# A change to a kernel

A Trainium2 kernel in raw Bass for eight cores. Each change is traced through the code before it is run; then its result is given, and at the end why.

## The inputs

From the reference program:

~~~python
kernel_name = 'mk_seq_postln_d1_jaxref_1024_6e1247'
def setup_inputs(seed: int = 0):
    np.random.seed(seed)
    _w = jnp.asarray
    def _L0_attn_setup():
        import jax, jax.numpy as jnp
        import numpy as np
        B, L, D = (4, 2048, 1024)
        S = 4096
        DV = 1024
        key = jax.random.key(seed)
        k1, k2, k3 = jax.random.split(key, 3)
        return {'inputs': jax.random.normal(k1, (B, L, D), dtype=jnp.float32), 'key_param_tokens': jax.random.normal(k2, (S, D), dtype=jnp.float32), 'value_param_tokens': jax.random.normal(k3, (S, DV), dtype=jnp.float32)}
    _L0_attn_in = _L0_attn_setup()
    def _L0_ffn_setup():
        import jax, jax.numpy as jnp
        import numpy as np
        B, S, D_MODEL, D_HIDDEN = (4, 2048, 1024, 4096)
        def act_quant(x):
            scale = 127.0 / jnp.clip(jnp.max(jnp.abs(x), axis=-1, keepdims=True), 1e-05)
            return jnp.clip(jnp.round(x * scale), -128, 127) / scale
        def weight_quant(w):
            scale = 1.0 / jnp.clip(jnp.mean(jnp.abs(w)), 1e-05)
            return jnp.clip(jnp.round(w * scale), -1, 1) / scale
        def bit_linear(x, w):
            xq = x + jax.lax.stop_gradient(act_quant(x) - x)
            wq = w + jax.lax.stop_gradient(weight_quant(w) - w)
            return jnp.einsum('bsd,hd->bsh', xq, wq)
        def depthwise_conv1d(x_bcl, w, b):
            y = jax.lax.conv_general_dilated(x_bcl, w, window_strides=(1,), padding=[(1, 1)], dimension_numbers=('NCH', 'OIH', 'NCH'), feature_group_count=x_bcl.shape[1])
            return y + b[None, :, None]
        key = jax.random.key(seed)
        ks = jax.random.split(key, 5)
        lim1 = 1.0 / np.sqrt(D_MODEL)
        lim2 = 1.0 / np.sqrt(D_HIDDEN)
        limc = 1.0 / np.sqrt(3.0)
        return {'x': jax.random.normal(ks[0], (B, S, D_MODEL), dtype=jnp.float32), 'w1': jax.random.uniform(ks[1], (D_HIDDEN, D_MODEL), jnp.float32, -lim1, lim1), 'conv_w': jax.random.uniform(ks[2], (D_HIDDEN, 1, 3), jnp.float32, -limc, limc), 'conv_b': jax.random.uniform(ks[3], (D_HIDDEN,), jnp.float32, -limc, limc), 'w2': jax.random.uniform(ks[4], (D_MODEL, D_HIDDEN), jnp.float32, -lim2, lim2)}
    _L0_ffn_in = _L0_ffn_setup()
    _d = {
        "L0_attn_inputs": _L0_attn_in["inputs"],
        "L0_attn_key_param_tokens": _L0_attn_in["key_param_tokens"],
        "L0_attn_value_param_tokens": _L0_attn_in["value_param_tokens"],
        "L0_ffn_w1": _L0_ffn_in["w1"],
        "L0_ffn_conv_w": _L0_ffn_in["conv_w"],
        "L0_ffn_conv_b": _L0_ffn_in["conv_b"],
        "L0_ffn_w2": _L0_ffn_in["w2"],
    }
    _x0 = _d["L0_attn_inputs"]
    _d["L0_attn_inputs"] = jax.random.normal(jax.random.fold_in(jax.random.key(seed), 1), (16, 2048, 1024), dtype=_x0.dtype)
    del _x0
    return _d
~~~

## The kernel

This version passes the check below. Parts that the changes do not touch are left out, as marked.

~~~python
import contextlib
import numpy as np
import concourse.bass as bass
import concourse.mybir as mybir
from concourse.ap import AP
from concourse.bass_utils import run_bass_kernel_spmd
F32 = mybir.dt.float32
BF16 = mybir.dt.bfloat16
I32 = mybir.dt.int32
I16 = mybir.dt.int16
I8 = mybir.dt.int8
F8 = mybir.dt.float8e4
# ... lines 13 to 17 left out
def W(*items):
    out = []
    for it in items:
        if it is None:
            continue
        if isinstance(it, tuple) and it and all(
                sub is None or isinstance(sub, tuple) for sub in it):
            for sub in it:
                if sub is not None and sub[1] > 0:
                    out.append(sub)
            continue
        s, v = it
        if v > 0:
            out.append((s, v))
    return tuple(out)
TRUNCATE_AT = None
class Sched:
# ... lines 35 to 43 left out
    def cur(self, sem):
        return (sem, self.cnt.get(sem, 0))
# ... lines 46 to 56 left out
    def barrier(self):
        f = W(*[(s, v) for s, v in self.cnt.items()])
        for e in ENGINES:
            self.streams[e].append((f, None, None, self.seq))
        self.seq += 1
# ... lines 62 to 85 left out
def build_core(D=1024, S=4096, H=4096, L=2048, Bc=2):
    TA = 512
    T = Bc * L
    d8, s32, h32 = D // 128, S // 128, H // 128
    nA = T // TA
    nT = TA // 128
    nW = T // TA
    nWq = L // TA
    sqrtS = float(np.float32(np.sqrt(S)))
    ndh = max(1, D // 512)
    dw = D // ndh
    nbn = max(1, D // 512)
    UW = 512
    NWT = 4
    nKc, nVc = 16, 16
    kc_w = S // nKc
# ... lines 102 to 106 left out
    xT_in = nc.dram_tensor("xT", [nA, 128, d8 * TA], F32, kind="ExternalInput").ap()
    kT_in = nc.dram_tensor("kT", [nKc, 128, d8 * kc_w], F32, kind="ExternalInput").ap()
    v_in = nc.dram_tensor("v", [128, s32 * D], F32, kind="ExternalInput").ap()
    w1T_in = nc.dram_tensor("w1T", [D, H], F32, kind="ExternalInput").ap()
    w2T_in = nc.dram_tensor("w2T", [H, D], F32, kind="ExternalInput").ap()
    cwb_in = nc.dram_tensor("cwb", [H, 4], F32, kind="ExternalInput").ap()
    out_hbm = nc.dram_tensor("out", [T, D], F32, kind="ExternalOutput").ap()
    y_sc = nc.dram_tensor("y_sc", [T, D], F32, kind="Internal").ap()
    yqT_sc = nc.dram_tensor("yqT_sc", [D, T], BF16, kind="Internal").ap()
    w1T_sc = nc.dram_tensor("w1T_sc", [D, H], F8, kind="Internal").ap()
# ... lines 117 to 123 stand in the diff
                 + [f"qs{i}" for i in range(2)] + [f"ql{i}" for i in range(2)]
                 + [f"qo{i}" for i in range(2)])
    sems = {s: outer.enter_context(nc.semaphore(s)) for s in sem_names}
    sc = Sched()
    O = sc.op
    pA = outer.enter_context(nc.psum_tensor("pA", [128, 2048], F32))
    pB = outer.enter_context(nc.psum_tensor("pB", [128, 1536], F32))
    pC = pB[:, 1024:1536]
    pDf = outer.enter_context(nc.psum_tensor("pD", [128, 512], F32))
    pD = pDf.bitcast(BF16)
    identb = sbuf("identb", [128, 128], BF16)
    identf = sbuf("identf", [128, 128], F32)
    ones_c = sbuf("ones_c", [128, 1], F32)
    ones_sq = sbuf("ones_sq", [128, 128], F32)
    ry_all = sbuf("ry_all", [128, T // 128], F32)
    R1 = sbuf("R1", [128, 16384], F32)
    R2 = sbuf("R2", [128, 16384], F32)
    R3 = sbuf("R3", [128, 8192], F32)
    mhalf = sbuf("mhalf", [128, 4], F32)
    cwb_sb = sbuf("cwb_sb", [128, h32 * 4], F32)
    wtot = sbuf("wtot", [128, 2], F32)
    wsc = sbuf("wsc", [128, 2], F32)
    mwv = sbuf("mwv", [128, 2], F32)
    m2s_col = sbuf("m2s_col", [128, 1], F32)
    def ident_init(g, buf):
# ... lines 149 to 182 stand in the diff
            W(last["xT"]), "qxT", 16)
    last = {k: None for k in ("xT", "mm1", "pC", "pD", "acc", "rl2", "y", "yqT", "ry", "mm2")}
    pA_free = [None] * 4
    pB_free = [None] * 2
    sq_free = [None] * 2
# ... lines 188 to 193 stand in the diff
        k_ok.append(O("gpsimd", lambda g, c=c: g.dma_start(
            out=KT[:, d8 * kc_w * c:d8 * kc_w * (c + 1)], in_=kT_in[c]),
            (), f"qk{c}", 16))
    O("gpsimd", lambda g: g.memset(identb[:], 0.0), (), "gp")
    O("gpsimd", lambda g: ident_init(g, identb), W(sc.cur("gp")), "gp")
    O("gpsimd", lambda g: g.memset(identf[:], 0.0), (), "gp")
    O("gpsimd", lambda g: ident_init(g, identf), W(sc.cur("gp")), "gp")
    for buf, val in ((ones_c, 1.0), (ones_sq, 1.0), (mhalf, -0.5)):
        O("gpsimd", lambda g, b=buf, v=val: g.memset(b[:], v), (), "gp")
    consts_ok = sc.cur("gp")
# ... lines 204 to 211 left out
    cwb_ok = sc.cur("qc")
# ... lines 213 to 221 left out
    wst = {"ld": 0, "n": 0, "free": [None] * NWT, "qfree": [None] * 2, "scale_ok": None}
    w_ld = {}
    def issue_wload():
# ... lines 225 to 228 left out
        src, _, r, cc, _ = units[u % nU]
# ... lines 230 to 265 left out
    def tern_unit(u):
        b, qb = u % NWT, u % 2
        _, dst, r, cc, col = units[u - nU]
# ... lines 269 to 279 left out
    means = list(range(nU))
    terns = list(range(nU, 2 * nU))
    def wstep(n, on_act=False):
        for _ in range(n):
            if means:
                mean_unit(means.pop(0), on_act)
                if not means:
                    mean_finalize()
            elif terns:
                tern_unit(terns.pop(0))
    def emit_yq(n, q_ok):
        b = n % 2
        for j in range(d8):
            O("tensor", lambda t, j=j, b=b: t.transpose(
                pD[:, 128 * j:128 * (j + 1)],
                yqb[b][:, 128 * j:128 * (j + 1)], identb[:]),
                W(q_ok, last["pD"], consts_ok) if j == 0 else (),
                "pe" if j == d8 - 1 else None)
        yqb_free[b] = sc.cur("pe")
        O("vector", lambda v, b=b: v.tensor_copy(yqT_sb[:], pD[:]),
          W(sc.cur("pe"), yqTs_free[0]), "ve")
        last["pD"] = sc.cur("ve")
        yqTs_free[0] = O("gpsimd", lambda s, n=n, b=b: s.dma_start(
# ... lines 303 to 309 stand in the diff
    for _ in range(NWT):
        issue_wload()
    def kcol(ss, j):
        return d8 * kc_w * (128 * ss // kc_w) + kc_w * j + (128 * ss) % kc_w
    pend_yq = []
    later = []
    def ln1(n, tt, zb, ps, banks, mm_ok, rl2_ok):
        t = {}
        def evac():
# ... lines 319 to 329 left out
        def aggr():
# ... lines 331 to 333 left out
            t["mv"] = sc.cur("ve")
            t["rstd"] = O("gpsimd", lambda g: g.tensor_tensor(
                rstd[:], ve1[:], mhalf[:, 0:1], ALU.pow),
                W(sc.cur("ve"), consts_ok), "gp")
        def norm():
            O("vector", lambda v: v.tensor_scalar(
                z[zb][:], z[zb][:], mv[:, 0:1], rstd[:], ALU.subtract, ALU.mult),
                W(t["rstd"], t["z"], t["mv"]), "ve")
            t["y"] = sc.cur("ve")
# ... lines 343 to 348 stand in the diff
        def scales():
            O("vector", lambda v: v.tensor_scalar(am[:, 0:1], am[:, 0:1], 1e-5, None, ALU.max),
              W(sc.cur("ve")), "ve")
            am_ok = sc.cur("ve")
            O("vector", lambda v: v.reciprocal(am[:, 1:2], am[:, 0:1]), W(am_ok), "ve")
            O("vector", lambda v: v.tensor_scalar(
                ry_all[:, n:n + 1], am[:, 0:1], 1.0 / 127.0, None, ALU.mult),
                W(am_ok), "ve")
            O("vector", lambda v: v.tensor_scalar(am[:, 1:2], am[:, 1:2], 127.0, None, ALU.mult),
# ... lines 358 to 374 left out
    def row_norms():
        for c in range(nT):
            O("tensor", lambda t, c=c: t.matmul(
                pC[:, c:c + 1], acc[:, 128 * c:128 * (c + 1)], ones_c[:],
                start=True, stop=True),
                W(acc_ok, last["pC"], consts_ok) if c == 0 else (),
                "pe" if c == nT - 1 else None)
        last["acc"] = sc.cur("pe")
        O("vector", lambda v: v.tensor_scalar(
            rl2a[:], pC[:, 0:nT], 1.0 / S, None, ALU.mult),
            W(sc.cur("pe"), last["rl2"]), "ve")
        last["pC"] = sc.cur("ve")
        last["rl2"] = O("gpsimd", lambda g: g.tensor_tensor(
# ... lines 388 to 644 stand in the diff
        hb, cb2 = c % 3, c % 3
        O("scalar", lambda s: s.activation(
            ca[cb2][:], htr[hb][:, 0:TA], AF.Identity,
            scale=cwb_sb[:, 4 * c:4 * c + 1], bias=cwb_sb[:, 4 * c + 3:4 * c + 4]),
            W(D1_tok[c], cwb_ok, ca_free[cb2]), "ac")
        a1 = sc.cur("ac")
        if all_vector(c):
            return a1, a1
        O("scalar", lambda s: s.activation(
# ... lines 654 to 662 left out
    def add_taps(c, a1, a2):
        hb, cb2 = c % 3, c % 3
# ... lines 665 to 676 left out
        htr_free[hb] = (d2, a2)
# ... lines 678 to 684 left out
    silu_tok = {}
    def silu(w, c0, nc_):
        edge = hc[:].rearrange("p (c t e) -> p c t e", e=2, t=TA)[
            :, c0 // 2:(c0 + nc_) // 2, 0:TA:TA - 1, :]
        eng, sem = ("vector", "ve") if all_vector(c0 + nc_ - 1) else ("gpsimd", "gp")
        e_ok = O(eng, lambda g: g.tensor_tensor(
            edge, corr_w[:, w, c0 // 2:(c0 + nc_) // 2, :, :], edge, ALU.add),
            W(add_tok[c0 + nc_ - 2], add_tok[c0 + nc_ - 1], hl_ok[c0 + nc_ - 1]), sem)
        silu_tok[c0 + nc_] = O("scalar", lambda s: s.activation(
            hc[:, TA * c0:TA * (c0 + nc_)], hc[:, TA * c0:TA * (c0 + nc_)], AF.Silu),
            W(e_ok), "ac")
    def part_max(c0, nc_, t0, t1, dst):
# ... lines 697 to 703 stand in the diff
    def finals_b(w, red_ok):
# ... lines 705 to 716 stand in the diff
        O("vector", lambda v: v.reciprocal(s24[:], am4[:]), W(am_ok), "ve")
# ... lines 718 to 730 stand in the diff
        hw = TA // 2
        o = hw * half
        src = hcp[:, NG // 2 * g:NG // 2 * (g + 1), :, o:o + hw]
        dst = hq[:].rearrange("p (c t) -> p c t", c=h32)[:, NG * g:NG * (g + 1), o:o + hw]
        O("vector", lambda v, k=k, src=src, o=o: v.tensor_tensor(
            qi[k][:].rearrange("p (c e t) -> p c e t", c=NG // 2, e=2), src,
            pDf[:, o:o + hw].unsqueeze(1).unsqueeze(1).to_broadcast([128, NG // 2, 2, hw]),
            ALU.mult),
            W(s2_ok[w], qi_free[k]), "ve")
        d5 = sc.cur("ve")
# ... lines 741 to 747 stand in the diff
        hq_ok[(w, half, g)] = qi_free[k]
    due = []
    def mm4(w, tt, k):
        pr = tt % 2
        half = tt // 2
        for h in range(ndh):
            O("tensor", lambda t, k=k, h=h, tt=tt, pr=pr: t.matmul(
                pA[:, 1024 * pr + 512 * h:1024 * pr + 512 * (h + 1)],
# ... lines 756 to 763 stand in the diff
                fr[f"hq{half}"] = sc.cur("pe")
            due.extend(ln2(w, tt, sc.cur("pe")))
    def ln2(w, tt, mm_ok):
        n = nT * w + tt
        pr, yb = tt % 2, n % 2
        t = {}
        def evac():
# ... lines 771 to 777 stand in the diff
                O("vector", lambda v, bb=bb: v.bn_stats(
                    bst[:, 6 * bb:6 * (bb + 1)], yw[yb][:, 512 * bb:512 * (bb + 1)]),
                    W(ev), "ve")
        def aggr():
            O("vector", lambda v: v.bn_aggr(mvb[:], bst[:]), W(sc.cur("ve")), "ve")
            t["mv"] = sc.cur("ve")
            O("vector", lambda v: v.tensor_scalar(veb[:], mvb[:, 1:2], 1e-5, None, ALU.add),
              W(t["mv"]), "ve")
            t["rs"] = O("gpsimd", lambda g: g.tensor_tensor(
                rsb[:], veb[:], mhalf[:, 0:1], ALU.pow), W(sc.cur("ve"), fr["rsb"]), "gp")
        def norm():
# ... lines 789 to 796 left out
                out=out_hbm[128 * n:128 * (n + 1), :], in_=yw[yb][:]), W(o_ok), f"qo{yb}", 16)
            if n + 2 < nW * nT:
                load_y(n + 2)
        return [evac, stats, aggr, norm]
    def step_due(n=1):
        for _ in range(n):
            if due:
                due.pop(0)()
    def take(mm, n):
# ... lines 806 to 811 stand in the diff
        if w + 1 == nW:
            take(mm, 8)
            for g in halves:
                quant(w, 1, g)
                take(mm, 8)
                step_due()
            while mm:
                take(mm, 8)
                step_due()
# ... lines 821 to 831 stand in the diff
            m3(w1, c)
            if len(prev) == 2:
                add_taps(*prev.pop(0))
# ... lines 835 to 853 stand in the diff
        add_taps(*prev.pop(0))
        silu(w1, 30, 2)
        if w1 + 1 < nW:
            load_window(w1 + 1)
        step_due()
        part_max(24, 4, 0, TA, pm)
        join_max()
        take(mm, 20)
# ... lines 862 to 868 left out
        d_ok = finals_b(w1, max_ok)
# ... lines 870 to 892 left out
def kernel(L0_attn_inputs, L0_attn_key_param_tokens, L0_attn_value_param_tokens,
# ... lines 894 to 897 left out
    w1 = np.asarray(L0_ffn_w1, dtype=np.float32)
    w2 = np.asarray(L0_ffn_w2, dtype=np.float32)
    S, D = k.shape
# ... lines 901 to 908 left out
    B, L, D = x.shape
# ... lines 910 to 925 left out
~~~

## The check

Each version is built for the chip and then run in the instruction-level simulator with its race detector on. The run must end, and the outputs must be finite and agree with the reference within bounds. A version can fail by a data race, a semaphore race, a deadlock, NaN or inf, wrong values, a read of memory that it has not written, or a refusal by the build. The simulator fills memory that was never written with NaN and refuses most reads of bytes that still belong to an earlier tile. The race detector takes semaphore waits and drains, with what follows from them, as order. Queue order serves between TensorE's matmuls and transposes, except in the row-tile case below; on another engine it does not order a compute instruction's write after an earlier compute instruction's read, whatever the distance. It also counts as data races, when nothing orders them, two engines on one PSUM bank and 32-partition quadrant, reads included; two matmuls from different row tiles of one tiling mode into one bank and quadrant; and two Pool instructions in which different Q7 cores both read or both write the same 16 partitions, the cores being counted from each operand's start partition. A wait on an engine's compute instruction covers its earlier compute instructions. Most reads of SBUF or PSUM bytes last written under another tensor's name are refused, padding included.

## Change 1, to the kernel above

~~~diff
--- before.py
+++ after.py
@@ -117,7 +117,7 @@
     w2T_sc = nc.dram_tensor("w2T_sc", [H, D], F8, kind="Internal").ap()
     outer = contextlib.ExitStack()
     sbuf = lambda name, shape, dt=F32: outer.enter_context(nc.sbuf_tensor(name, shape, dt))
-    sem_names = (["pe", "ve", "ac", "gp", "qc", "qxT", "qw1", "qw2", "qt", "qh"]
+    sem_names = (["pe", "ve", "ac", "gp", "qc", "qxT", "qw1", "qw1b", "qw2", "qt", "qh"]
                  + [f"qk{i}" for i in range(nKc)] + [f"qv{i}" for i in range(nVc)]
                  + [f"qx{i}" for i in range(3)] + [f"qy{i}" for i in range(3)]
                  + [f"qq{i}" for i in range(2)] + [f"qg{i}" for i in range(NWT)]
@@ -149,34 +149,61 @@
         return g.affine_select(out=buf[:], in_=buf[:], compare_op=ALU.not_equal,
                                fill=1.0, base=0, pattern=[[-1, 128]],
                                channel_multiplier=1)
-    pa = contextlib.ExitStack()
-    asb = lambda name, shape, dt=F32: pa.enter_context(nc.sbuf_tensor(name, shape, dt))
     KT = R1.bitcast(BF16)
     W8 = R1.bitcast(F8)
     W1T = W8[:, 0:d8 * H]
     W2T = W8[:, d8 * H:d8 * H + h32 * D]
     V_sb = R2.bitcast(BF16)
     g_sb = R3.bitcast(BF16)
-    xT_sb = asb("xT_sb", [128, d8 * TA], BF16)
-    z = [asb(f"z{i}", [128, D], F32) for i in range(3)]
-    qtmp = asb("qtmp", [128, D // 2], F32)
-    yqb = [asb(f"yqb{i}", [128, D], BF16) for i in range(2)]
-    yqT_sb = asb("yqT_sb", [128, D], BF16)
-    sq = [asb(f"sq{i}", [128, TA], F32) for i in range(2)]
-    acc = asb("acc", [128, TA], F32)
-    wtmp = [asb(f"wtmp{i}", [128, UW], F32) for i in range(NWT)]
-    wqi = asb("wqi", [128, UW], I16)
-    wqb = [asb(f"wqb{i}", [128, UW], F8) for i in range(2)]
     nU1 = (d8 * H) // UW
     nU2 = (h32 * D) // UW
-    wsum = asb("wsum", [128, nU1 + nU2], F32)
-    rl2 = asb("rl2", [128, nT], F32)
-    rl2a = asb("rl2a", [128, nT], F32)
-    bnst = asb("bnst", [128, nbn * 6], F32)
-    mv = asb("mv", [128, 2], F32)
-    ve1 = asb("ve1", [128, 1], F32)
-    rstd = asb("rstd", [128, 1], F32)
-    am = asb("am", [128, 2], F32)
+    nH = 2 * (nW - 1)
+    xT_sb = sbuf("xT_sb", [128, d8 * TA], BF16)
+    X = sbuf("X", [128, 4224], F32)
+    Z = sbuf("Z", [128, 5120], F32)
+    Xh, X8 = X.bitcast(I16), X.bitcast(F8)
+    Zb, Z8 = Z.bitcast(BF16), Z.bitcast(I8)
+    sq = [X[:, TA * i:TA * (i + 1)] for i in range(2)]
+    acc = X[:, 1024:1536]
+    wtmp = [X[:, 1536 + UW * i:1536 + UW * (i + 1)] for i in range(NWT)]
+    wqi = Xh[:, 2 * 3584:2 * 3584 + UW]
+    wqb = [X8[:, 4 * 3840 + UW * i:4 * 3840 + UW * (i + 1)] for i in range(2)]
+    wsum = X[:, 4096:4096 + nU1 + nU2]
+    z = [Z[:, D * i:D * (i + 1)] for i in range(3)]
+    qtmp = Z[:, 3072:3584]
+    yqb = [Zb[:, 2 * 3584 + D * i:2 * 3584 + D * (i + 1)] for i in range(2)]
+    yqT_sb = Zb[:, 2 * 4608:2 * 4608 + D]
+    yqTw = xT_sb
+    htr = [X[:, (TA + 2) * i:(TA + 2) * (i + 1)] for i in range(3)]
+    ca = [X[:, 1544 + TA * i:1544 + TA * (i + 1)] for i in range(3)]
+    corr = X[:, 3080:3080 + nW * h32 * 2]
+    S_sb = [X[:, 3592:3592 + TA], Z[:, 4608:5120]]
+    bord = X[:, 4104:4104 + 8 * nH]
+    yw = [Z[:, D * i:D * (i + 1)] for i in range(2)]
+    qi = [Z8[:, 4 * 2048 + 2048 * i:4 * 2048 + 2048 * (i + 1)] for i in range(2)]
+    runmax = Z[:, 3072:3584]
+    pm = Z[:, 3584:4096]
+    ct = Z[:, 4096:4608]
+    diag = pm
+    yqh = sbuf("yqh", [128, d8 * nH], BF16)
+    Sh = sbuf("Sh", [128, nH], F32)
+    shd = sbuf("shd", [128, nH], F32)
+    ryw = sbuf("ryw", [128, T // 128], F32)
+    am4 = sbuf("am4", [128, nT], F32)
+    s24 = sbuf("s24", [128, nT], F32)
+    rh2 = [sbuf(f"rh2{i}", [128, nT], F32) for i in range(2)]
+    bst = sbuf("bst", [128, 12], F32)
+    mvb = sbuf("mvb", [128, 2], F32)
+    veb = sbuf("veb", [128, 1], F32)
+    rsb = sbuf("rsb", [128, 1], F32)
+    nmr = sbuf("nmr", [128, 1], F32)
+    rl2 = sbuf("rl2", [128, nT], F32)
+    rl2a = sbuf("rl2a", [128, nT], F32)
+    bnst = sbuf("bnst", [128, nbn * 6], F32)
+    mv = sbuf("mv", [128, 2], F32)
+    ve1 = sbuf("ve1", [128, 1], F32)
+    rstd = sbuf("rstd", [128, 1], F32)
+    am = sbuf("am", [128, 2], F32)
     def load_xT(i):
         return O("gpsimd", lambda g, i=i: g.dma_start(
             out=xT_sb[:], in_=xT_in[i]),
@@ -188,6 +215,7 @@
     z_free = [None] * 3
     yqb_free = [None] * 2
     yqTs_free = [None]
+    y_st, yqT_st = {}, {}
     xT_ok = load_xT(0)
     k_ok, v_ok = [], []
     for c in range(nKc):
@@ -303,7 +331,7 @@
             out=yqT_sc.rearrange("(j p) t -> p j t", p=128)[:, :, 128 * n:128 * (n + 1)],
             in_=yqT_sb[:].rearrange("p (j t) -> p j t", j=d8)),
             W(sc.cur("ve")), "qq0", 16)
-        last["yqT"] = None
+        yqT_st[n] = yqTs_free[0]
     for n in range(3):
         load_x(n)
     wst["free"] = [v_ok[-1]] * NWT
@@ -343,6 +371,7 @@
             t["st"] = O("gpsimd", lambda s: s.dma_start(
                 out=y_sc[128 * n:128 * (n + 1), :], in_=z[zb][:]),
                 W(t["y"]), f"qy{zb}", 16)
+            y_st[n] = t["st"]
         def maxabs():
             O("vector", lambda v: v.reduce_max(
                 am[:, 0:1], z[zb][:], axis=AX.X, apply_absolute_value=True), W(t["y"]), "ve")
@@ -388,257 +417,162 @@
             rl2[:], rl2a[:], mhalf[:, 0:nT], ALU.pow),
             W(sc.cur("ve"), consts_ok), "gp")
         return last["rl2"]
-    def mm2(dst, tt, h, k, free):
+    def mm2(dst, tt, h, k, free, sig=False):
         O("tensor", lambda t: t.matmul(
             dst, g_sb[:, k * TA + 128 * tt:k * TA + 128 * (tt + 1)],
             V_sb[:, k * D + dw * h:k * D + dw * (h + 1)],
             start=(k == 0), stop=(k == s32 - 1)),
             W(g_ok[k], v_ok[k // vc_n], free if k == 0 else None),
-            "pe" if k == s32 - 1 else None)
-    for i in range(nA):
-        g_ok = []
-        for ss in range(s32):
-            b = ss % 2
-            lo = 512 * b
-            for j in range(d8):
-                O("tensor", lambda t, ss=ss, j=j, lo=lo: t.matmul(
-                    pB[:, lo:lo + TA],
-                    KT[:, kcol(ss, j):kcol(ss, j) + 128],
-                    xT_sb[:, j * TA:(j + 1) * TA],
-                    start=(j == 0), stop=(j == d8 - 1)),
-                    W(xT_ok, k_ok[(128 * ss) // kc_w], pB_free[b]) if j == 0 else (),
-                    "pe" if j == d8 - 1 else None)
-            mm_ok = sc.cur("pe")
-            O("scalar", lambda s, ss=ss, lo=lo: s.activation(
-                g_sb[:, ss * TA:(ss + 1) * TA], pB[:, lo:lo + TA], AF.Gelu),
-                W(mm_ok, last["mm2"] if ss == 0 and i > 0 else None), "ac")
-            pB_free[b] = sc.cur("ac")
-            g_ok.append(sc.cur("ac"))
-            O("scalar", lambda s, ss=ss, b=b: s.activation(
-                sq[b][:], g_sb[:, ss * TA:(ss + 1) * TA], AF.Square),
-                W(sc.cur("ac"), sq_free[b]), "ac")
-            if ss == 0:
-                O("vector", lambda v, b=b: v.tensor_copy(acc[:], sq[b][:]),
-                  W(sc.cur("ac"), last["acc"]), "ve")
-            else:
-                O("vector", lambda v, b=b: v.tensor_tensor(acc[:], acc[:], sq[b][:], ALU.add),
-                  W(sc.cur("ac"), acc_ok), "ve")
-            acc_ok = sc.cur("ve")
-            sq_free[b] = acc_ok
-            if later:
-                later.pop(0)()
-            elif i > 0 and (means or ss % 2 or i == nA - 1):
-                wstep(1)
-            if ss % 8 == 5 and pend_yq:
-                emit_yq(*pend_yq.pop(0))
-        while later:
-            later.pop(0)()
-        last["xT"] = sc.cur("pe")
-        if i + 1 < nA:
-            xT_ok = load_xT(i + 1)
-        if i == 0:
-            places = [(pA[:, 0:512], pA[:, 512:1024]), (pA[:, 1024:1536], pA[:, 1536:2048]),
-                      (pB[:, 0:512], pB[:, 512:1024])]
-            pB_old = (pB_free[0], pB_free[1])
-            m_ok = {}
-            for k in range(s32):
-                for tt in range(3):
-                    for h in range(ndh):
-                        mm2(places[tt][h], tt, h, k, pB_old if tt == 2 else None)
-                    m_ok[tt] = sc.cur("pe")
-                if k == 3:
-                    rl2_ok = row_norms()
-            parts = [ln1(tt, tt, tt, ps, banks, m_ok[tt], rl2_ok) for tt, ps, banks in (
-                (0, pA[:, 0:D], ((pA_free, 0), (pA_free, 1))),
-                (1, pA[:, 1024:1024 + D], ((pA_free, 2), (pA_free, 3))),
-                (2, pB[:, 0:D], ((pB_free, 0), (pB_free, 1))))]
-            for p in parts:
-                p[0]()
-            for step in parts[0][1:]:
-                step()
-            later += parts[1][1:] + parts[2][1:]
-        for tt in range(3 if i == 0 else 0, nT):
-            n = i * nT + tt
-            zb = n % 3
-            b0 = 0 if i == 0 else 2 * (tt % 2)
-            for h in range(ndh):
-                for k in range(s32):
-                    mm2(pA[:, 512 * (b0 + h):512 * (b0 + h) + dw], tt, h, k, pA_free[b0 + h])
-                mm_ok = sc.cur("pe")
-                if h == 0 and len(pend_yq) == 2:
-                    emit_yq(*pend_yq.pop(0))
-                if tt == 0 and h == 0:
-                    rl2_ok = row_norms()
-            steps = ln1(n, tt, zb, pA[:, 512 * b0:512 * b0 + D],
-                        ((pA_free, b0), (pA_free, b0 + 1)), mm_ok, rl2_ok)
-            if tt == nT - 1 and i + 1 < nA:
-                wstep(8, True)
-                later += steps
-                continue
-            for q, step in enumerate(steps):
-                step()
-                if i > 0 and q in (2, 7):
-                    wstep(3 if means else 1 + (q == 2), True)
-        last["mm2"] = sc.cur("pe")
-    wstep(len(terns))
-    while pend_yq:
-        emit_yq(*pend_yq.pop(0))
-    lastmm1 = last["xT"]
-    w1_free = W(lastmm1, wst["qfree"][0], wst["qfree"][1])
-    w1_ok = O("sync", lambda s: s.dma_start(
-        out=W1T[:, 0:d8 * H].rearrange("p (j h) -> p j h", j=d8),
-        in_=w1T_sc.rearrange("(j p) h -> p j h", p=128)), w1_free, "qw1", 16)
-    w2_ok = O("sync", lambda s: s.dma_start(
-        out=W2T[:].rearrange("p (c d) -> p c d", c=h32),
-        in_=w2T_sc.rearrange("(c p) d -> p c d", p=128)), w1_free, "qw2", 16)
-    pa.close()
-    sc.barrier()
+            "pe" if k == s32 - 1 or (sig and k % 2 == 1) else None)
     hc = R2
     hcp = hc[:].rearrange("p (c t e) -> p c e t", c=h32 // 2, e=2)
     hct = hc[:].rearrange("p (c t e) -> p t c e", c=h32 // 2, e=2)
     hq = R3.bitcast(BF16)
-    nH = 2 * (nW - 1)
-    yqTw = sbuf("yqTw", [128, d8 * TA], BF16)
-    yqh = sbuf("yqh", [128, d8 * nH], BF16)
-    corr = sbuf("corr", [128, nW * h32 * 2], F32)
-    Sh = sbuf("Sh", [128, nH], F32)
-    shd = sbuf("shd", [128, nH], F32)
-    ryw = sbuf("ryw", [128, T // 128], F32)
-    S_sb = [sbuf(f"S_sb{i}", [128, TA], F32) for i in range(2)]
-    htr = [sbuf(f"htr{i}", [128, TA + 2], F32) for i in range(3)]
-    ca = [sbuf(f"ca{i}", [128, TA], F32) for i in range(3)]
-    ct = sbuf("ct", [128, TA], F32)
-    runmax = sbuf("runmax", [128, TA], F32)
-    pm = sbuf("pm", [128, TA], F32)
-    diag = pm
-    qi = [sbuf(f"qi{i}", [128, 2048], I8) for i in range(2)]
-    yw = [sbuf(f"yw{i}", [128, D], F32) for i in range(2)]
-    am4 = sbuf("am4", [128, nT], F32)
-    s24 = sbuf("s24", [128, nT], F32)
-    rh2 = [sbuf(f"rh2{i}", [128, nT], F32) for i in range(2)]
-    bst = sbuf("bst", [128, 12], F32)
-    mvb = sbuf("mvb", [128, 2], F32)
-    veb = sbuf("veb", [128, 1], F32)
-    rsb = sbuf("rsb", [128, 1], F32)
-    nmr = sbuf("nmr", [128, 1], F32)
-    fr = {"yqTw": None, "S0": None, "S1": None, "pD": None, "diag": None, "red": None,
+    fr = {"yqTw": None, "S0": None, "S1": None, "diag": None, "red": None,
           "hq0": None, "hq1": None, "nmr": None, "rsb": None, "ct": None}
     ms_free = [None, None, None]
     htr_free = [None] * 3
     ca_free = [None] * 3
     hc_free = [None] * h32
     qi_free = [None] * 2
-    pA_free = [None, None]
     yw_free = [None, None]
     yl = {}
     S_ok, yq_ok, s2_ok, rh2_ok = {}, {}, {}, {}
     hq_ok = {}
     D1_tok, add_tok = {}, {}
+    got = {}
     def load_window(w):
         yq_ok[w] = O("sync", lambda s, w=w: s.dma_start(
             out=yqTw[:].rearrange("p (j t) -> p j t", j=d8),
             in_=yqT_sc.rearrange("(j p) t -> p j t", p=128)[:, :, TA * w:TA * (w + 1)]),
-            W(fr["yqTw"]), "qt", 16)
+            W(fr["yqTw"], yqT_st[nT * w + nT - 1]), "qt", 16)
     def load_y(n):
         yl[n] = O("sync", lambda s, n=n: s.dma_start(
             out=yw[n % 2][:], in_=y_sc[128 * n:128 * (n + 1), :]),
-            W(yw_free[n % 2]), f"ql{n % 2}", 16)
-    def diag_of(src, ready):
+            W(yw_free[n % 2], y_st[n]), f"ql{n % 2}", 16)
+    def load_ffn():
+        fr["yqTw"] = last["xT"]
+        load_window(0)
+        w1v = W1T[:, 0:d8 * H].rearrange("p (j h) -> p j h", j=d8)
+        w1s = w1T_sc.rearrange("(j p) h -> p j h", p=128)
+        w_free = W(last["xT"], wst["qfree"][0], wst["qfree"][1])
+        got["w1"] = [O("sync", lambda s, q=q: s.dma_start(
+            out=w1v[:, :, H // 2 * q:H // 2 * (q + 1)],
+            in_=w1s[:, :, H // 2 * q:H // 2 * (q + 1)]), w_free, ("qw1", "qw1b")[q], 16)
+            for q in range(2)]
+        got["w2"] = O("sync", lambda s: s.dma_start(
+            out=W2T[:].rearrange("p (c d) -> p c d", c=h32),
+            in_=w2T_sc.rearrange("(c p) d -> p c d", p=128)), w_free, "qw2", 16)
+    def diag_of(src, ready, buf):
         O("vector", lambda v: v.tensor_tensor(
-            diag[:].rearrange("p (c t) -> p c t", c=nT),
+            buf[:].rearrange("p (c t) -> p c t", c=nT),
             identf[:].unsqueeze(1).to_broadcast([128, nT, 128]),
             src.unsqueeze(2).to_broadcast([128, nT, 128]), ALU.mult),
-            W(ready, fr["diag"]), "ve")
+            W(ready, fr["diag"], consts_ok), "ve")
         return sc.cur("ve")
-    def rows_to_all(dst_psum, free_tok, ready):
-        fr["diag"] = O("tensor", lambda t: t.matmul(dst_psum, ones_sq[:], diag[:],
+    def rows_to_all(dst_psum, free_tok, ready, buf):
+        fr["diag"] = O("tensor", lambda t: t.matmul(dst_psum, ones_sq[:], buf[:],
                                                     start=True, stop=True),
                        W(ready, free_tok), "pe")
         return fr["diag"]
-    def s_prep_a(w):
-        return diag_of(ryw[:, nT * w:nT * (w + 1)], ryw_ok)
-    def s_prep_b(w, ready):
-        ok = rows_to_all(pDf[:], fr["pD"], ready)
+    def s_prep_a(w, buf):
+        return diag_of(ryw[:, nT * w:nT * (w + 1)], got["ryw"], buf)
+    def s_prep_b(w, ready, buf):
+        ok = rows_to_all(pDf[:], last["pD"], ready, buf)
         S_ok[w] = O("scalar", lambda s: s.activation(S_sb[w % 2][:], pDf[:], AF.Copy),
-                    W(ok, fr[f"S{w % 2}"]), "ac")
-        fr["pD"] = S_ok[w]
-    load_window(0)
-    for n in range(2):
-        load_y(n)
-    for b in range(1, nW):
-        O("sync", lambda s, b=b: s.dma_start(
-            out=yqh[:].rearrange("p (j e) -> p j e", j=d8)[:, :, 2 * b - 2:2 * b],
-            in_=yqT_sc.rearrange("(j p) t -> p j t", p=128)[:, :, TA * b - 1:TA * b + 1]),
-            (), "qh", 16)
-    yqh_ok = sc.cur("qh")
-    O("vector", lambda v: v.tensor_scalar(ryw[:], ry_all[:], mwv[:, 0:1], None, ALU.mult),
-      W(wst["mw_ok"]), "ve")
-    ryw_ok = sc.cur("ve")
-    O("vector", lambda v: v.memset(corr[:], 0.0), (), "ve")
-    for i in range(3):
-        O("vector", lambda v, i=i: v.memset(htr[i][:], 0.0), (), "ve")
-    zero_ok = sc.cur("ve")
-    O("vector", lambda v: v.tensor_scalar(
-        shd[:, 0:nH:2], ryw[:, nT - 1:T // 128 - 1:nT], identf[:, 127:128], None, ALU.mult),
-        W(ryw_ok), "ve")
-    O("vector", lambda v: v.tensor_scalar(
-        shd[:, 1:nH:2], ryw[:, nT:T // 128:nT], identf[:, 0:1], None, ALU.mult),
-        W(ryw_ok), "ve")
-    for b in range(nWq, nW, nWq):
-        O("vector", lambda v, b=b: v.memset(shd[:, 2 * b - 2:2 * b], 0.0),
-          W(sc.cur("ve")), "ve")
-    O("tensor", lambda t: t.matmul(pDf[:, 0:nH], ones_sq[:], shd[:], start=True, stop=True),
-      W(sc.cur("ve")), "pe")
-    O("vector", lambda v: v.tensor_copy(Sh[:], pDf[:, 0:nH]), W(sc.cur("pe")), "ve")
-    sh_ok = sc.cur("ve")
-    fr["pD"] = sh_ok
-    s_prep_b(0, s_prep_a(0))
+                    W(ok, fr[f"S{w % 2}"], yqTs_free[0] if w == 1 else None), "ac")
+        last["pD"] = S_ok[w]
+    def ffn_setup():
+        old = W(last["acc"], wst["qfree"][0], wst["qfree"][1])
+        O("vector", lambda v: v.memset(corr[:], 0.0), old, "ve")
+        for i in range(3):
+            O("vector", lambda v, i=i: v.memset(htr[i][:, 0:TA + 2:TA + 1], 0.0), old, "ve")
+        got["zero"] = sc.cur("ve")
+        scale_rows(0, nT)
+        s_prep_b(0, s_prep_a(0, ca[2]), ca[2])
+    def scale_rows(n0, n1):
+        O("vector", lambda v: v.tensor_scalar(
+            ryw[:, n0:n1], ry_all[:, n0:n1], mwv[:, 0:1], None, ALU.mult),
+            W(wst["mw_ok"], sc.cur("ve")), "ve")
+        got["ryw"] = sc.cur("ve")
+    def borders_setup():
+        for b in range(1, nW):
+            O("sync", lambda s, b=b: s.dma_start(
+                out=yqh[:].rearrange("p (j e) -> p j e", j=d8)[:, :, 2 * b - 2:2 * b],
+                in_=yqT_sc.rearrange("(j p) t -> p j t", p=128)[:, :, TA * b - 1:TA * b + 1]),
+                W(yqT_st[nT * b]), "qh", 16)
+        got["yqh"] = sc.cur("qh")
+        scale_rows(nT, T // 128 - nT + 1)
+        O("vector", lambda v: v.tensor_scalar(
+            shd[:, 0:nH:2], ryw[:, nT - 1:T // 128 - 1:nT], identf[:, 127:128], None,
+            ALU.mult), W(got["ryw"]), "ve")
+        O("vector", lambda v: v.tensor_scalar(
+            shd[:, 1:nH:2], ryw[:, nT:T // 128:nT], identf[:, 0:1], None, ALU.mult),
+            W(got["ryw"]), "ve")
+        for b in range(nWq, nW, nWq):
+            O("vector", lambda v, b=b: v.memset(shd[:, 2 * b - 2:2 * b], 0.0),
+              W(sc.cur("ve")), "ve")
+        O("tensor", lambda t: t.matmul(pDf[:, 0:nH], ones_sq[:], shd[:],
+                                       start=True, stop=True),
+          W(sc.cur("ve"), last["pD"]), "pe")
+        O("vector", lambda v: v.tensor_copy(Sh[:], pDf[:, 0:nH]), W(sc.cur("pe")), "ve")
+        last["pD"] = got["sh"] = sc.cur("ve")
+    def border_mm(o):
+        for c in range(8 * o, 8 * o + 8):
+            for j in range(d8):
+                O("tensor", lambda t, c=c, j=j: t.matmul(
+                    pB[:, 1024 + nH * c:1024 + nH * (c + 1)],
+                    W1T[:, j * H + 128 * c:j * H + 128 * (c + 1)],
+                    yqh[:, j * nH:(j + 1) * nH], start=(j == 0), stop=(j == d8 - 1)),
+                    W(got["yqh"], got["w1"][c // 16], ms_free[2]) if j == 0 else (),
+                    "pe" if j == d8 - 1 else None)
+        got[("hp", o)] = sc.cur("pe")
+    def border_corr(o):
+        hp = pB[:, 1024 + 8 * nH * o:1024 + 8 * nH * (o + 1)].rearrange(
+            "p (c n) -> p c n", c=8)
+        bv = bord[:].rearrange("p (c n) -> p c n", c=8)
+        O("vector", lambda v: v.tensor_tensor(
+            bv, hp, Sh[:].unsqueeze(1).to_broadcast([128, 8, nH]), ALU.mult),
+            W(got[("hp", o)], got["sh"], sc.cur("ve")), "ve")
+        ok = sc.cur("ve")
+        cv = corr.rearrange("p (w c e q) -> p e c q w", w=nW, e=2, q=2)
+        tv = cwb_sb[:].rearrange("p (c q k) -> p k c q", q=2, k=4)
+        sv = bord[:].rearrange("p (c q w e) -> p e c q w", q=2, e=2, w=nW - 1)
+        for e, tap, w0 in ((0, 0, 1), (1, 2, 0)):
+            for q in range(2):
+                O("vector", lambda v, e=e, tap=tap, w0=w0, q=q: v.tensor_tensor(
+                    cv[:, e, 4 * o:4 * o + 4, q, w0:w0 + nW - 1], sv[:, e, :, q, :],
+                    tv[:, tap, 4 * o:4 * o + 4, q].unsqueeze(2).to_broadcast(
+                        [128, 4, nW - 1]), ALU.mult),
+                    W(ok, got["zero"], cwb_ok), "ve")
+        for c in range(8 * o, 8 * o + 8):
+            hl_ok[c] = sc.cur("ve")
     hl_ok = [None] * h32
+    win = [0]
     corr_w = corr[:].rearrange("p (w c e q) -> p w c e q", w=nW, e=2, q=2)
     def m3(w, c):
-        b = c % 2
-        lo = 512 * (c % 3)
+        bk = c % (3 if w else 2)
+        lo = 512 * bk
         for j in range(d8):
             O("tensor", lambda t, c=c, j=j, lo=lo: t.matmul(
                 pB[:, lo:lo + TA],
                 W1T[:, j * H + 128 * c:j * H + 128 * (c + 1)],
                 yqTw[:, j * TA:(j + 1) * TA], start=(j == 0), stop=(j == d8 - 1)),
-                W(yq_ok[w], w1_ok, ms_free[c % 3]) if j == 0 else (),
+                W(yq_ok[w], got["w1"][c // 16], ms_free[bk]) if j == 0 else (),
                 "pe" if j == d8 - 1 else None)
         ok = sc.cur("pe")
-        if w == 0:
-            for j in range(d8):
-                O("tensor", lambda t, c=c, j=j: t.matmul(
-                    pA[:, 1024 + 512 * b:1024 + 512 * b + nH],
-                    W1T[:, j * H + 128 * c:j * H + 128 * (c + 1)],
-                    yqh[:, j * nH:(j + 1) * nH], start=(j == 0), stop=(j == d8 - 1)),
-                    W(yqh_ok, hl_ok[c - 2] if c >= 2 else None) if j == 0 else (),
-                    "pe" if j == d8 - 1 else None)
-        hok = sc.cur("pe")
         if c == h32 - 1:
             fr["yqTw"] = ok
         hb = c % 3
         O("vector", lambda v, lo=lo, hb=hb: v.tensor_tensor(
             htr[hb][:, 1:TA + 1], pB[:, lo:lo + TA], S_sb[w % 2][:], ALU.mult),
-            W(ok, S_ok[w], htr_free[hb], zero_ok), "ve")
-        ms_free[c % 3] = sc.cur("ve")
+            W(ok, S_ok[w], htr_free[hb], got["zero"]), "ve")
+        ms_free[bk] = sc.cur("ve")
         D1_tok[c] = sc.cur("ve")
         if c == h32 - 1:
             fr[f"S{w % 2}"] = sc.cur("ve")
-        if w == 0:
-            o = 1024 + 512 * b
-            for e, tap, w0 in ((0, 0, 1), (1, 2, 0)):
-                hl_ok[c] = O("vector", lambda v, c=c, e=e, tap=tap, w0=w0, o=o:
-                             v.scalar_tensor_tensor(
-                                 corr_w[:, w0:w0 + nW - 1, c // 2, e, c % 2],
-                                 pA[:, o + e:o + nH:2],
-                                 cwb_sb[:, 4 * c + tap:4 * c + tap + 1], Sh[:, e:nH:2],
-                                 ALU.mult, ALU.mult),
-                             W(hok, sh_ok, zero_ok, cwb_ok), "ve")
-            if c == h32 - 1:
-                pA_free[1] = sc.cur("ve")
     def tap_mid(c):
-        return c % 3 == 1 and c < h32 - 2
+        return win[0] > 0 and c % 3 == 1 and c < h32 - 2
     def all_vector(c):
         return c == h32 - 1
     def taps(c):
@@ -697,7 +631,7 @@
         O("vector", lambda v: v.tensor_reduce(
             dst[:, t0:t1], hct[:, t0:t1, c0 // 2:(c0 + nc_) // 2, :], axis=AX.XY, op=ALU.max,
             apply_absolute_value=True),
-            W(silu_tok[c0 + nc_], fr["red"], fr["diag"], sc.cur("ve")), "ve")
+            W(silu_tok[c0 + nc_], yqb_free[0], fr["red"], fr["diag"], sc.cur("ve")), "ve")
     def join_max():
         O("vector", lambda v: v.tensor_tensor(runmax[:], pm[:], runmax[:], ALU.max),
           W(sc.cur("ve")), "ve")
@@ -705,12 +639,12 @@
         for c in range(nT):
             O("tensor", lambda t, c=c: t.transpose(
                 pDf[:, 128 * c:128 * (c + 1)], runmax[:, 128 * c:128 * (c + 1)], identf[:]),
-                W(red_ok, fr["pD"]) if c == 0 else (), "pe" if c == nT - 1 else None)
+                W(red_ok, last["pD"]) if c == 0 else (), "pe" if c == nT - 1 else None)
         fr["red"] = sc.cur("pe")
         O("vector", lambda v: v.reduce_max(
             am4[:], pDf[:].rearrange("p (c t) -> p c t", c=nT), axis=AX.X),
             W(sc.cur("pe")), "ve")
-        fr["pD"] = sc.cur("ve")
+        last["pD"] = sc.cur("ve")
         O("vector", lambda v: v.tensor_scalar(am4[:], am4[:], 1e-5, None, ALU.max),
           W(sc.cur("ve")), "ve")
         am_ok = sc.cur("ve")
@@ -718,13 +652,13 @@
         O("vector", lambda v: v.tensor_scalar(s24[:], s24[:], 127.0, None, ALU.mult),
           W(sc.cur("ve")), "ve")
         s24_ok = sc.cur("ve")
-        d_ok = diag_of(s24[:], s24_ok)
+        d_ok = diag_of(s24[:], s24_ok, diag)
         O("vector", lambda v, w=w: v.tensor_scalar(
             rh2[w % 2][:], am4[:], m2s_col[:], None, ALU.mult), W(am_ok), "ve")
         rh2_ok[w] = sc.cur("ve")
         return d_ok
     def finals_c(w, ready):
-        s2_ok[w] = rows_to_all(pDf[:], fr["pD"], ready)
+        s2_ok[w] = rows_to_all(pDf[:], last["pD"], ready, diag)
     NG = 8
     def quant(w, half, g):
         k = (half * (h32 // NG) + g) % 2
@@ -741,7 +675,7 @@
         if half == 1:
             for c in range(NG * g, NG * (g + 1)):
                 hc_free[c] = d5
-            fr["pD"] = d5
+            last["pD"] = d5
         qi_free[k] = O("scalar", lambda s, k=k, dst=dst: s.activation(
             dst, qi[k][:].rearrange("p (c t) -> p c t", c=NG), AF.Copy),
             W(d5, fr[f"hq{half}"]), "ac")
@@ -756,8 +690,8 @@
                 hq[:, TA * k + 128 * tt:TA * k + 128 * (tt + 1)],
                 W2T[:, D * k + dw * h:D * k + dw * (h + 1)],
                 start=(k == 0), stop=(k == h32 - 1)),
-                W(hq_ok[(w, half, k // NG)], w2_ok,
-                  pA_free[pr] if k == 0 else None) if h == 0 else (),
+                W(hq_ok[(w, half, k // NG)], got["w2"],
+                  pA_free[2 * pr] if k == 0 else None) if h == 0 else (),
                 "pe" if k == h32 - 1 and h == ndh - 1 else None)
         if k == h32 - 1:
             if tt % 2 == 1:
@@ -771,7 +705,7 @@
             O("vector", lambda v: v.scalar_tensor_tensor(
                 yw[yb][:], pA[:, 1024 * pr:1024 * pr + D], rh2[w % 2][:, tt:tt + 1], yw[yb][:],
                 ALU.mult, ALU.add), W(mm_ok, rh2_ok[w], yl.pop(n)), "ve")
-            pA_free[pr] = sc.cur("ve")
+            pA_free[2 * pr] = sc.cur("ve")
         def stats():
             ev = sc.cur("ve")
             for bb in range(2):
@@ -806,6 +740,120 @@
         for _ in range(n):
             if mm:
                 mm4(*mm.pop(0))
+    for i in range(nA):
+        g_ok = []
+        for ss in range(s32):
+            b = ss % 2
+            lo = 512 * b
+            for j in range(d8):
+                O("tensor", lambda t, ss=ss, j=j, lo=lo: t.matmul(
+                    pB[:, lo:lo + TA],
+                    KT[:, kcol(ss, j):kcol(ss, j) + 128],
+                    xT_sb[:, j * TA:(j + 1) * TA],
+                    start=(j == 0), stop=(j == d8 - 1)),
+                    W(xT_ok, k_ok[(128 * ss) // kc_w], pB_free[b]) if j == 0 else (),
+                    "pe" if j == d8 - 1 else None)
+            mm_ok = sc.cur("pe")
+            O("scalar", lambda s, ss=ss, lo=lo: s.activation(
+                g_sb[:, ss * TA:(ss + 1) * TA], pB[:, lo:lo + TA], AF.Gelu),
+                W(mm_ok, last["mm2"] if ss == 0 and i > 0 else None), "ac")
+            pB_free[b] = sc.cur("ac")
+            g_ok.append(sc.cur("ac"))
+            O("scalar", lambda s, ss=ss, b=b: s.activation(
+                sq[b][:], g_sb[:, ss * TA:(ss + 1) * TA], AF.Square),
+                W(sc.cur("ac"), sq_free[b]), "ac")
+            if ss == 0:
+                O("vector", lambda v, b=b: v.tensor_copy(acc[:], sq[b][:]),
+                  W(sc.cur("ac"), last["acc"]), "ve")
+            else:
+                O("vector", lambda v, b=b: v.tensor_tensor(acc[:], acc[:], sq[b][:], ALU.add),
+                  W(sc.cur("ac"), acc_ok), "ve")
+            acc_ok = sc.cur("ve")
+            sq_free[b] = acc_ok
+            if later:
+                later.pop(0)()
+            elif i > 0 and (means or ss % 2 or ss % 8 == 0 or i == nA - 1):
+                wstep(1)
+            if ss % 8 == 5 and pend_yq:
+                emit_yq(*pend_yq.pop(0))
+        while later:
+            later.pop(0)()
+        last["xT"] = sc.cur("pe")
+        if i + 1 < nA:
+            xT_ok = load_xT(i + 1)
+        if i == 0:
+            places = [(pA[:, 0:512], pA[:, 512:1024]), (pA[:, 1024:1536], pA[:, 1536:2048]),
+                      (pB[:, 0:512], pB[:, 512:1024])]
+            pB_old = (pB_free[0], pB_free[1])
+            m_ok = {}
+            for k in range(s32):
+                for tt in range(3):
+                    for h in range(ndh):
+                        mm2(places[tt][h], tt, h, k, pB_old if tt == 2 else None)
+                    m_ok[tt] = sc.cur("pe")
+                if k == 3:
+                    rl2_ok = row_norms()
+            parts = [ln1(tt, tt, tt, ps, banks, m_ok[tt], rl2_ok) for tt, ps, banks in (
+                (0, pA[:, 0:D], ((pA_free, 0), (pA_free, 1))),
+                (1, pA[:, 1024:1024 + D], ((pA_free, 2), (pA_free, 3))),
+                (2, pB[:, 0:D], ((pB_free, 0), (pB_free, 1))))]
+            for p in parts:
+                p[0]()
+            for step in parts[0][1:]:
+                step()
+            later += parts[1][1:] + parts[2][1:]
+        print(i, len(means), len(terns))
+        if i == nA - 1:
+            wstep(len(terns))
+            load_ffn()
+        for tt in range(3 if i == 0 else 0, nT if i + 1 < nA else 2):
+            n = i * nT + tt
+            zb = n % 3
+            b0 = 0 if i == 0 else 2 * (tt % 2)
+            for h in range(ndh):
+                for k in range(s32):
+                    mm2(pA[:, 512 * (b0 + h):512 * (b0 + h) + dw], tt, h, k, pA_free[b0 + h])
+                mm_ok = sc.cur("pe")
+                if h == 0 and len(pend_yq) == 2:
+                    emit_yq(*pend_yq.pop(0))
+                if tt == 0 and h == 0:
+                    rl2_ok = row_norms()
+                    if i == nA - 1:
+                        ffn_setup()
+            steps = ln1(n, tt, zb, pA[:, 512 * b0:512 * b0 + D],
+                        ((pA_free, b0), (pA_free, b0 + 1)), mm_ok, rl2_ok)
+            if tt == nT - 1 and i + 1 < nA:
+                wstep(8, True)
+                later += steps
+                continue
+            for q, step in enumerate(steps):
+                step()
+                if i > 0 and q in (2, 7):
+                    wstep(3 if means else 1 + (q == 2), True)
+            if i == nA - 1:
+                while pend_yq:
+                    emit_yq(*pend_yq.pop(0))
+        last["mm2"] = sc.cur("pe")
+    tiles = {}
+    def values(k):
+        for tt in (2, 3):
+            for h in range(ndh):
+                b0 = 2 * (tt % 2)
+                mm2(pA[:, 512 * (b0 + h):512 * (b0 + h) + dw], tt, h, k, pA_free[b0 + h],
+                    tt == 3 and h == 1)
+            tiles[tt] = sc.cur("pe")
+        if k == s32 - 1:
+            hc_free[k - 1] = hc_free[k] = fr["hq0"] = fr["hq1"] = sc.cur("pe")
+            for tt in (2, 3):
+                b0 = 2 * (tt % 2)
+                n = (nA - 1) * nT + tt
+                due.extend(ln1(n, tt, n % 3, pA[:, 512 * b0:512 * b0 + D],
+                               ((pA_free, b0), (pA_free, b0 + 1)), tiles[tt], rl2_ok))
+                due.append(lambda: emit_yq(*pend_yq.pop(0)))
+        elif k % 2 == 1:
+            hc_free[k - 1] = hc_free[k] = sc.cur("pe")
+    ms_free[0], ms_free[1], ms_free[2] = pB_free[0], pB_free[1], last["pC"]
+    borders_setup()
     for w in range(-1, nW):
         mm = [(w, tt, k) for tt in range(nT) for k in range(h32)] if w >= 0 else []
         halves = [0, 1, 2, 3] if w >= 0 else []
@@ -821,11 +869,16 @@
             step_due(len(due))
             break
         w1 = w + 1
+        win[0] = w1
+        first = w1 == 0
         prev = []
         if halves:
             quant(w, 1, halves.pop(0))
         for c in range(h32):
-            if c < 4:
+            if first and c < 16:
+                values(2 * c)
+                values(2 * c + 1)
+            elif c < 4:
                 take(mm, 8)
             elif c >= 6 and c % 8 != 7:
                 take(mm, 1)
@@ -835,19 +888,30 @@
             prev.append((c,) + taps(c))
             if c >= 6 and c % 4 == 2:
                 silu(w1, c - 6, 4)
-            if c in (12, 20, 27):
-                part_max(c // 8 * 8 - 8, 8, 0, TA // 2, runmax if c == 12 else pm)
-            if c in (13, 21, 28):
-                part_max(c // 8 * 8 - 8, 8, TA // 2, TA, runmax if c == 13 else pm)
-                if c > 13:
-                    join_max()
+            if first and 2 <= c < 6:
+                border_mm(c - 2)
+            if first and 3 <= c < 7:
+                border_corr(c - 3)
+            for q, at in enumerate((25, 27, 29) if first else (12, 20, 27)):
+                if c == at:
+                    part_max(8 * q, 8, 0, TA // 2, pm if q else runmax)
+                if c == at + 1:
+                    part_max(8 * q, 8, TA // 2, TA, pm if q else runmax)
+                    if q:
+                        join_max()
+            if first and c == 25:
+                scale_rows(T // 128 - nT + 1, T // 128)
+                for n in range(2):
+                    load_y(n)
             if c % 2 == 1 and halves:
                 quant(w, 1, halves.pop(0))
-            if c == 7 and w1 + 1 < nW:
-                s_ready = s_prep_a(w1 + 1)
-            if c == 10 and w1 + 1 < nW:
-                s_prep_b(w1 + 1, s_ready)
-            if 2 <= c < 28:
+            if c == (26 if first else 7) and w1 + 1 < nW:
+                s_ready = s_prep_a(w1 + 1, diag)
+            if c == (27 if first else 10) and w1 + 1 < nW:
+                s_prep_b(w1 + 1, s_ready, diag)
+            if first and c >= 16:
+                step_due(2)
+            elif 2 <= c < 28:
                 step_due()
         silu(w1, 28, 2)
         add_taps(*prev.pop(0))
~~~

### Trace

1. The hunks in order.
- Semaphore list: adds `qw1b`.
- Scratch: phase-one and phase-two buffers become slices of `X` [128, 4224] and `Z` [128, 5120]. `yqTw` becomes `xT_sb`, and small tiles become permanent.
- `y_st`, `yqT_st`: store tokens kept per tile.
- `mm2`: gains `sig`. `pa.close()` and `sc.barrier()` disappear.
- New `load_ffn`, `ffn_setup`, `scale_rows`, `borders_setup`, `border_mm`, `border_corr`. Border products move from `pA` to `pB[:, 1024:1536]`.
- `m3`: two banks in the first window, three later. `tap_mid` looks at `win`.
- `part_max` gains `yqb_free[0]`. `fr["pD"]` becomes `last["pD"]`, and `pA_free` is shared.
- The attention loop moves below the FFN helpers. Its last two tiles go through `values(k)` and `due`.
- Window loop: border calls at c = 2..6, `load_y` at c = 25, shifted maxima and S preparation.

2. Layout of `X`. `sq` is 0–1024, `acc` 1024–1536, `wtmp` 1536–3584, `wqi` 3584–3840, `wqb` 3840–4096, `wsum` 4096–4224 (64 + 64 units). Over these lie `htr` 0–1542, `ca` 1544–3080, `corr` 3080–3592, `S_sb[0]` 3592–4104 and `bord` 4104–4216 (8·14 = 112). Both ends fit. All are views of one tensor, so the other-name rule is not met.

3. Is the first reuse of `X` ordered? `old = W(last["acc"], wst["qfree"][0], wst["qfree"][1])` makes the memsets wait for the row-norm matmuls and the final ternary stores. `row_norms` itself waited `acc_ok`, which follows the `sq` reads. `scale_rows` then waits `sc.cur("ve")`, `diag_of` waits `got["ryw"]`, the matmul waits the diag, and the `S_sb[0]` activation waits the matmul. The chain closes this reuse, including `ca[2]` as diag buffer: ScalarE has waited for that matmul before it writes `ca[2]` as a tap.

4. Weights. `load_ffn` runs after `wstep(len(terns))`, with `w_free` holding `last["xT"]` and both store slots. W1T uses R1 bytes 0–32767 and W2T 32768–65535, over KT, whose last reader is `last["xT"]`. Columns 0–2047 signal `qw1` and the rest `qw1b`; chunk c takes `got["w1"][c // 16]`, and 16·128 = 2048. This agrees.

5. R2: does `hc` overwrite V too early? V row k covers R2 columns 512k to 512k+511. At step c, `values(2c)` and `values(2c+1)` run, and `hc_free[k - 1] = hc_free[k] = sc.cur("pe")` is set at odd k. Trip c = 0 frees 0 and 1, c = 7 frees 14 and 15, c = 15 frees 30 and 31. The taps of chunk c′ are issued after `values` has freed its rows, so the token exists when needed. The lines of `taps` and `add_taps` that wait on it are left out. The freeing token is signalled by tile 3, half 1, the last matmul issued for each k, and the Trainium skill's TensorE page has matmuls complete in program order.

6. PSUM bank of the borders. `pB[:, 1024:1536]` is a single 2 KiB bank (bank 2 of `pB`). Octave o occupies columns 1024+112o to 1024+112o+111. All four octaves lie in that bank on all 128 partitions.
- c = 2: `border_mm(0)` writes columns 1024–1135.
- c = 3: `border_mm(1)` writes 1136–1247, then `border_corr(0)` reads 1024–1135 on VectorE.
- c = 5: `border_mm(3)` writes 1360–1471, while `border_corr(2)` reads 1248–1359.
- c = 6: `border_corr(3)` only.

7. Is the matmul of octave 1 ordered against the read of octave 0? The matmul waits `W(got["yqh"], got["w1"][c // 16], ms_free[2])`. `ms_free[2]` is `last["pC"]`, set by the row-norm read long before; nothing sets it to a `border_corr` token, and `m3` in window 0 touches only banks 0 and 1. In the other direction, `border_corr(0)` waits `got[("hp", 0)]`, `got["sh"]` and `sc.cur("ve")`. The token for octave 0 is taken after `border_mm(0)`, so it does not cover `border_mm(1)`.

8. Could a wait from elsewhere close it? On PE, before `border_mm(1)` stand `values(6)`, `values(7)` and `m3(0, 3)`. `m3(0, 3)` waits `ms_free[1]`, the VectorE scaling of chunk 1, which comes before `border_corr(0)`. On VectorE, the instruction before the border read is at latest from the c = 3 scaling and taps, which wait for `m3(0, 3)`, a matmul before `border_mm(1)`. No edge runs either way. So TensorE writes and VectorE reads one bank and quadrant unordered. The skill's PSUM page says disjoint columns of one bank still collide and that the hardware does not arbitrate. The stated check counts this as a data race. The same pair recurs with octaves 2/1 and 3/2.

9. Layout of `Z`: `z` 0–3072, `qtmp` 3072–3584, `yqb` 3584–4608, `yqT_sb` 4608–5120; `yw` covers `z[0]`, `z[1]`. The deferred tiles are n = 28+2 = 30 and 31, with `n % 3` equal to 0 and 1, so they use exactly those two slots.

10. What does `load_y(0)` at c = 25 wait for? `W(yw_free[n % 2], y_st[n])`: `yw_free[0]` is None and `y_st[0]` is tile 0's store, finished long since. Earlier sync entries are the border loads, up to `yqT_st[28]`. None of them follows tile 30. So the sync DMA may fill `z[0]` before or while tile 30 is accumulated, normalised and stored there. `load_y(1)` into `z[1]` against tile 31 is the same. Python order at c = 25 orders nothing between queues: a second unordered overlap.

11. Remaining aliases. `part_max` waits `yqb_free[0]` for `pm`, and `s_prep_b(1)` waits `yqTs_free[0]` before writing `S_sb[1]` over `yqT_sb`. By c = 25, `step_due(2)` has run nine times, 18 steps; the full number of steps in `ln1` stands in left-out lines. `scale_rows` there waits VectorE's latest count, so `ry_all` written before it is covered.

12. Weighing. No cycle of waits appeared in the traced lines, and the new operands are legal: VectorE takes one PSUM input in `border_corr`, and SBUF inputs start at partition 0. Two faults remain. The border matmuls against the border reads in `pB` bank 2 come first in the program and are unordered on every schedule; the `load_y` DMA over `z[0]` and `z[1]` is unordered as well. Wrong values might follow, but the detector should report first. The forecast is a data race, first in the border bank or at `load_y`.

Verdict before the run: it fails with a data race (chance of passing: 4 in 100).

### Result

The version failed with a data race.

~~~text
PsumBankConflict: PSUM bank conflict (core 0): DVE READ(pB) and the earlier PE WRITE(pB) both use PSUM bank 6, partitions 0-31, and nothing orders them: the earlier instruction is PE instruction #4455 and engine DVE is only synchronized with PE instructions through #4371.
Prior Instruction I-14682 :  PE Matmult out=[dt.float32@pB_set+1248:[[1536, 128], [1, 14]]] in=[dt.bfloat16@yqh_set+42:[[112, 128], [1, 14]], dt.float8e4@R1_set+14336:[[65536, 128], [1, 128]]] start_tensor_calc=False stop_tensor_calc=False tile_size=(128, 128) tile_position=(0, 0) 
Current Instruction I-4837 : DVE TensorTensor out=[dt.float32@X_set+4104:[[4224, 128], [1, 112]]] in=[dt.float32@pB_set+1024:[[1536, 128], [1, 112]], dt.float32@Sh_set:[[14, 128], [0, 8], [1, 14]]] op=AluOpType.mult  update:S[ve]++1
~~~

## Trying a fix

Steps 6 to 8 found it: PE's write at `pB_set+1248` is `border_mm(2)`, chunk 16; DVE's read at `pB_set+1024` is `border_corr(0)`, ordered only through #4371. Turns on bank 6 must alternate. Step 10's slot reuse also covers `qi` over tile 29's stored `z[2]`.

~~~diff
--- before.py
+++ after.py
@@ -536,4 +536,5 @@
             W(got[("hp", o)], got["sh"], sc.cur("ve")), "ve")
         ok = sc.cur("ve")
+        ms_free[2] = ok
         cv = corr.rearrange("p (w c e q) -> p e c q w", w=nW, e=2, q=2)
         tv = cwb_sb[:].rearrange("p (c q k) -> p k c q", q=2, k=4)
@@ -889,8 +890,10 @@
             if c >= 6 and c % 4 == 2:
                 silu(w1, c - 6, 4)
+            if first and 3 <= c < 7:
+                border_corr(c - 3)
             if first and 2 <= c < 6:
                 border_mm(c - 2)
-            if first and 3 <= c < 7:
-                border_corr(c - 3)
+            if first and c == 25:
+                step_due(len(due))
             for q, at in enumerate((25, 27, 29) if first else (12, 20, 27)):
                 if c == at:
@@ -902,4 +905,7 @@
             if first and c == 25:
                 scale_rows(T // 128 - nT + 1, T // 128)
+                for e in range(2):
+                    yw_free[e] = (y_st[nA * nT - 2 + e], yqb_free[e])
+                qi_free[0] = qi_free[1] = y_st[nA * nT - 3]
                 for n in range(2):
                     load_y(n)
~~~

Each octave's matmuls now follow the previous octave's read through `ms_free[2]`, as does `m3` in the next window. All waits name tokens already issued, so no cycle arises. `load_y` waits for the stores and transposes of tiles 30 and 31, `qi` for tile 29's store; with `due` empty at c = 25 those tokens are current. What remains is another unordered alias, likely in left-out lines of `add_taps` or `ln1`. Chance of passing: 66 in 100.

The patched version failed with a data race.

~~~text
RaceCondition: Single-core race (core 0)
WRITE(Z) without proper synchronization with prior op READ(Z) which is PE instruction #4868, but this WRITE is only synchronized with PE instructions through #4867.
Prior Instruction I-15100 :  PE Matmult out=[dt.float32@pD_set:[[512, 128], [1, 512]]] in=[dt.float32@Z_set+3584:[[5120, 128], [1, 512]], dt.float32@ones_sq_set:[[128, 128], [1, 128]]] start_tensor_calc=True stop_tensor_calc=True tile_size=(128, 128) tile_position=(0, 0)  update:S[pe]++1
Current Instruction I-5049 : DVE TensorReduce out=[dt.float32@Z_set+3584:[[5120, 128], [1, 256]]] in=[dt.float32@R2_set+4096:[[16384, 128], [2, 256], [1024, 4], [1, 2]]] op=AluOpType.max axis=AxisListType.XY apply_absolute_value=True  update:S[ve]++1
~~~

### A second try, on top of the first

The first try's fault is gone; this is another that it hid. PE #4868 reads `pm` at `Z_set+3584` as the diagonal for `pD`: `s_prep_b(1, s_ready, diag)`, since `diag = pm`. The DVE TensorReduce reads `R2_set+4096`, chunks from 8, and writes 256 columns there: `part_max(8, 8, 0, TA // 2, pm)` at c = 27. `s_prep_a` fills the diagonal at c = 26, but the change puts `s_prep_b` at c = 27, below that `part_max`. The overwrite is thus issued before the matmul exists; its `fr["diag"]` is still an older token, hence #4867, and the matmul could also read maxima. The repair must place the matmul between fill and overwrite. Moving `s_prep_b` to c = 26 does so and gives the existing wait the right token; later windows prepare at 7 and 10, before 12, and need nothing.

~~~diff
--- before.py
+++ after.py
@@ -914,5 +914,5 @@
             if c == (26 if first else 7) and w1 + 1 < nW:
                 s_ready = s_prep_a(w1 + 1, diag)
-            if c == (27 if first else 10) and w1 + 1 < nW:
+            if c == (26 if first else 10) and w1 + 1 < nW:
                 s_prep_b(w1 + 1, s_ready, diag)
             if first and c >= 16:
~~~

At c = 26 the diagonal is filled and read; at c = 27 `part_max` waits that matmul through `fr["diag"]`. The c = 26 maximum goes to `runmax`, so nothing touches `pm` between. `S_sb[1]` may be written then, because `due` is empty from c = 25 and `yqTs_free[0]` names tile 31's store; `last["pD"]` chains the bank. The remaining risk is an unordered alias not yet reached, such as `ct` over `yqb[1]` or the `qi` and `yw` slots in window 0. Chance of passing: 77 in 100.

The patched version passed the check.

The run confirms order for every overlap the simulator met, with no chip run. No run separates the waits on `yw_free` and `qi_free`. Try 2's "hence #4867" misreads the count: `fr["diag"]` dates from `s_prep_b(0)`; by the printed order #4867 ends `m3(0, 27)`, which the scaling awaited. Octaves no longer overlap in the border bank; the `print` line remains.

## Why change 1 failed

Bank and quadrant, not columns, decide: the stated check and the Trainium skill's PSUM page agree, so a chip can meet the first fault too. Before, borders alternated two `pA` banks and waited `hl_ok[c - 2]`. The second rule: a wait in this code holds only the token present when it is issued, so a buffer's reader must be issued before the next writer that is to wait for it. Preparation at 7 and 10, ahead of maxima at 12, had kept that.

The trace in hindsight. The forecast was right. Steps 6 to 8 decided it: VectorE's synchronisation ends at `m3(0, 3)`, and 64 matmuls of `border_mm(1)`, 8 of `values`, 8 of `m3(0, 4)` and 4 of `border_mm(2)` give the gap of 84. The message names octaves 2 and 0; the trace's pair 1/0 lacks an order on the same printed waits.

Step 10 is false in "Earlier sync entries are the border loads": `load_ffn` also queues `load_window(0)` and three weight loads on sync. None follows tile 30, so its conclusion stands on the printed lines. No run reported it: the first run ended at the border bank, and the first try already added waits for tiles 30 and 31.

Step 11's 18 steps are those of `step_due(2)` alone. `values(31)` fills `due` at c = 15, and the `elif` branch then takes one, so there is room for 19 steps before `load_y` is reached.

Step 12 is false in "Two faults remain". The second run showed the reuse of `pm` as `diag` between c = 26 and c = 27, which step 11 passed over. The trace also did not weigh `qi` over `z[2]`, which tile 29's store reads; the patched version gives it a wait. For `ct` over `yqb[1]` it adds no explicit wait: after the drain VectorE has already waited for tile 31's transposes. The lines that write `ct` are left out, so its order rests on the run.

Steps 3, 5 and 11 rest partly on left-out lines; the patched version keeps the printed waits on which they rest, and it passed.

To carry over. When a change packs products that used alternating PSUM banks into disjoint columns of one bank, check that each new group of matmuls is ordered after the previous group's read; where the order comes from a stored token, that read must be issued first. When a scratch buffer has two uses, check that the reader of one is issued before the writer of the other and that the writer is ordered after it.
